# A change to a kernel

A Trainium2 kernel in raw Bass. Each change is traced through the code before it is run; then its result is given, and at the end why.

## The inputs

From the reference program:

~~~python
kernel_name = 'mk_gnn_preln_d1_gnn_r32_4359fb'
_drawn_inputs = setup_inputs
def setup_inputs(seed: int=0):
    np.random.seed(seed)
    _w = jnp.asarray
    def _rec_inputs():
        import jax
        import jax.numpy as jnp
        _gk = jax.random.key(seed)
        x = -0.0003713 + 1 * jax.random.normal(jax.random.fold_in(_gk, 1), (3125, 128), jnp.float32)
        _s = jax.random.randint(jax.random.fold_in(_gk, 2), (25000,), 0, 3125, jnp.int32)
        _d = jax.random.randint(jax.random.fold_in(_gk, 3), (25000,), 0, 3125, jnp.int32)
        _loop = jnp.arange(3125, dtype=jnp.int32)
        src = jnp.concatenate([_s, _d, _loop])
        dst = jnp.concatenate([_d, _s, _loop])
        _o = jnp.argsort(dst, stable=True)
        src = src[_o]
        dst = dst[_o]
        edge_attr_32 = 0.000312547 + 1.00004 * jax.random.normal(jax.random.fold_in(_gk, 11), (53125, 32), jnp.float32)
        return (x, src, dst, edge_attr_32)
    x, src, dst, edge_attr_32 = _rec_inputs()
    def _L0_gnn_setup():
        import jax, jax.numpy as jnp
        import numpy as np
        N = 3125
        E = 15625
        C_IN = 128
        C_OUT = 128
        C_EDGE = 32
        MESSAGE_STEPS = 2
        def _xavier(key, fan_in, fan_out):
            limit = float(np.sqrt(6.0 / (fan_in + fan_out)))
            return jax.random.uniform(key, (fan_in, fan_out), jnp.float32, -limit, limit)
        key = jax.random.key(seed)
        k = jax.random.split(key, 6)
        x = jax.random.normal(k[0], (N, C_IN), jnp.float32)
        edge_index = jax.random.randint(k[1], (2, E), 0, N, jnp.int64)
        edge_attr = jax.random.normal(k[2], (E, C_EDGE), jnp.float32)
        We1 = _xavier(k[3], 2 * C_IN + C_EDGE, C_OUT)
        be1 = jnp.zeros((C_OUT,), jnp.float32)
        We2 = _xavier(k[4], C_OUT, C_OUT)
        be2 = jnp.zeros((C_OUT,), jnp.float32)
        bias = jnp.zeros((C_OUT,), jnp.float32)
        return {'x': x, 'edge_index': edge_index, 'edge_attr': edge_attr, 'We1': We1, 'be1': be1, 'We2': We2, 'be2': be2, 'bias': bias}
    _L0_gnn_all = _L0_gnn_setup()
    _L0_gnn_in = {k: v for k, v in _L0_gnn_all.items() if k in ('We1', 'be1', 'We2', 'be2', 'bias')}
    del _L0_gnn_all
    return {'x': x, 'src': src, 'dst': dst, 'edge_attr_32': edge_attr_32, 'L0_gnn_We1': _L0_gnn_in['We1'], 'L0_gnn_be1': _L0_gnn_in['be1'], 'L0_gnn_We2': _L0_gnn_in['We2'], 'L0_gnn_be2': _L0_gnn_in['be2'], 'L0_gnn_bias': _L0_gnn_in['bias']}
def setup_inputs(seed=0):
    import zlib
    import numpy as np
    out = dict(_drawn_inputs(seed))
    spreads = {'L0_gnn_be1': (0.0, 0.1), 'L0_gnn_be2': (0.0, 0.1), 'L0_gnn_bias': (0.0, 0.1)}
    factors = {}
    for name, (base, spread) in spreads.items():
        noise = np.random.default_rng([zlib.crc32(name.encode()), seed]).standard_normal(out[name].shape)
        drawn = base * np.exp(spread * noise) if base else spread * noise
        out[name] = jnp.asarray(drawn.astype(out[name].dtype))
    for name, factor in factors.items():
        out[name] = (out[name] * factor).astype(out[name].dtype)
    return out
~~~

## The kernel

This version passes the check below. Parts that the changes do not touch are left out, as marked.

~~~python
import concourse.bass as bass
from concourse import mybir
from contextlib import ExitStack
N = 3125
E = 53125
C = 128
CE = 32
STEPS = 2
P = 128
NODE_TILES = -(-N // P)
NP = NODE_TILES * P
TILES = 4
EDGE_GROUP = TILES * P
GROUPS = -(-E // EDGE_GROUP)
EP = GROUPS * EDGE_GROUP
# ... lines 16 to 26 stand in the diff
    ALU = mybir.AluOpType
# ... lines 28 to 34 stand in the diff
    with ctx:
        def sb(name, shape, dt=fp32):
            return ctx.enter_context(nc.sbuf_tensor(name, shape, dt))
        def sem(name):
            return ctx.enter_context(nc.semaphore(name))
        ident = sb("ident", [P, P])
        ones = sb("ones", [P, 1])
        iota_nodes = sb("iota_nodes", [P, NP])
# ... lines 43 to 54 stand in the diff
        mv = sb("mv", [P, NODE_TILES, 2])
        rstd = sb("rstd", [P, NODE_TILES, 1])
        dst_pt = sb("dst_pt", [P, GROUPS, TILES], i32)
# ... lines 58 to 67 stand in the diff
        act_in = sb("act_in", [P, U, TILES, C])
        onehot = sb("onehot", [P, U, TILES, WINDOW])
        dst_f = sb("dst_f", [P, TILES])
        onehot_all = sb("onehot_all", [P, NP])
        bank = [ctx.enter_context(nc.psum_tensor(f"bank{b}", [P, 512], fp32)) for b in range(8)]
        x_in = [sem(f"x_in{b}") for b in range(len(BATCHES))]
        weights_in = sem("weights_in")
        tables_in = sem("tables_in")
        ident_zero = sem("ident_zero")
# ... lines 77 to 86 stand in the diff
        p_prod = sem("p_prod")
        q_prod = sem("q_prod")
        p_staged = sem("p_staged")
        q_staged = sem("q_staged")
        p_stored = [sem(f"p_stored{s}") for s in range(STEPS)]
        q_stored = [sem(f"q_stored{s}") for s in range(STEPS)]
        dve_chain = sem("dve_chain")
        extremes_ready = sem("extremes_ready")
        outside_sum = sem("outside_sum")
        outside_ready = sem("outside_ready")
# ... lines 97 to 100 left out
        gathered = [sem(f"gathered{u}") for u in range(U)]
        onehots_built = sem("onehots_built")
        pre_done = sem("pre_done")
        sum_done = sem("sum_done")
# ... lines 105 to 111 stand in the diff
        gen_onehot = sem("gen_onehot")
        gen_summed = sem("gen_summed")
        gen_added = sem("gen_added")
        gen_group_done = sem("gen_group_done")
# ... lines 116 to 152 stand in the diff
                if not first:
                    sp.wait_ge(onehots_built, done - U + 1)
                sp.dma_start(dst_rows[:, u, :],
                             dst_row[0:1, bass.ds(k * EDGE_GROUP, EDGE_GROUP)].to_broadcast([WINDOW, EDGE_GROUP])
# ... lines 157 to 183 stand in the diff
                    with sp.Fori(1, ITERS) as i:
                        for u in range(U):
                            windowed_group(s, i, u, False)
# ... lines 187 to 196 stand in the diff
            pool.wait_ge(ident_zero, 1)
            nc.gpsimd.affine_select(out=ident[:, :], in_=ident[:, :], compare_op=ALU.not_equal, fill=1.0, base=0,
                                    pattern=[[-1, P]], channel_multiplier=1).then_inc(ident_ready, 1)
            nc.gpsimd.iota(iota_part[:, :], pattern=[[0, 1]], base=0, channel_multiplier=1,
# ... lines 201 to 207 stand in the diff
            for s in range(STEPS):
                nc.gpsimd.memset(msgT[s][:, :], 0.0).then_inc(msg_zero, 1)
            def windowed_group(s, i, u, first):
                if not first:
                    pool.wait_ge(sum_done, s * GROUPS + i * U + u - U + 1)
                pool.wait_ge(idx_in[u], 16 * (s * ITERS + i + 1))
# ... lines 214 to 218 left out
            def general_group(s, g):
                seq = s * GROUPS + g
                pool.wait_ge(gen_in, 48 * (seq + 1))
                pool.sem_inc(groups_started, 1)
                for k, tab in enumerate((p_tab[s], q_tab[s])):
                    for j in range(TILES):
                        nc.gpsimd.indirect_dma_start(gath[:, k, j, :], None, tab,
                                                     bass.IndirectOffsetOnAxis(ap=src_idx[:, k, j:j + 1], axis=0)
# ... lines 227 to 233 stand in the diff
                    with pool.Fori(1, ITERS) as i:
# ... lines 235 to 290 stand in the diff
                    pe.wait_ge(hT0_done, b - 1)
# ... lines 292 to 307 stand in the diff
                pe.wait_ge(onehots_built, done + 1)
                if not first:
                    pe.wait_ge(sum_done, done - U + 1)
                for j in range(TILES):
                    last = nc.tensor.matmul(bank[u][:, j * C:(j + 1) * C], lhs[:, u, j * P:(j + 1) * P], rhs[:, u, :],
                                            start=True, stop=True)
                last.then_inc(pre_done, 1)
            def sum_messages(s, seq, u, first):
                pe.wait_ge(relu_done, seq + 1)
                if not first:
                    pe.wait_ge(msgs_added, seq - MB + 1)
                m = bank[4 + u % MB]
                for j in range(TILES):
                    last = nc.tensor.matmul(m[:, 0:WINDOW], act_in[:, u, j, :], onehot[:, u, j, :],
                                            start=(j == 0), stop=(j == TILES - 1))
                if s == 0:
                    for j in range(TILES):
                        half = onehot[:, u, j, :].bitcast(bf16).rearrange("p (n two) -> p n two", two=2)[:, :, 1]
                        last = nc.tensor.matmul(m[0:1, WINDOW:2 * WINDOW],
# ... lines 327 to 345 stand in the diff
                for j in range(TILES):
                    pe.wait_ge(gen_onehot, seq * TILES + j + 1)
                    for k in range(8):
                        last = nc.tensor.matmul(bank[k][:, 0:CHUNK], act_in[:, 0, j, :],
                                                onehot_all[:, k * CHUNK:(k + 1) * CHUNK], start=True, stop=True)
                    last.then_inc(gen_summed, 1)
                    if s == 0:
                        pe.wait_ge(gen_added, sums_before + 2 * j + 1)
                        for k in range(8):
                            last = nc.tensor.matmul(bank[k][0:1, 0:CHUNK], ones[:, :],
# ... lines 356 to 396 stand in the diff
            def link(ins):
# ... lines 398 to 442 stand in the diff
                dve.wait_ge(dstrow_in[u], 16 * (s * ITERS + i + 1))
                if not first:
                    dve.wait_ge(pre_done, done - U + 1)
                nc.vector.tensor_scalar(lhs[0:WINDOW, u, :], dst_rows[:, u, :],
                                        window_node[:, bass.ds(k, 1)], None, ALU.is_equal)
                if not first:
                    dve.wait_ge(msgs_summed, done - U + 1)
# ... lines 450 to 454 left out
            def add_gathered(s, seq, it, u, first):
                dve.wait_ge(pre_done, seq + 1)
                dve.wait_ge(gathered[u], TILES * 16 * (it + 1))
                if not first:
                    dve.wait_ge(msgs_summed, seq - U + 2)
                nc.vector.tensor_tensor(act_in[:, u, :, :].rearrange("p j c -> p (j c)"), bank[u][:, :],
                                        gath[:, u, :, :].rearrange("p j c -> p (j c)"), ALU.add
                                        ).then_inc(sum_done, 1)
            def add_messages(s, k, seq, u, first):
                base = dve.value_load(base_all[0:1, bass.ds(k, 1)], min_val=0, max_val=N)
                dve.wait_ge(msgs_summed, seq + 1)
                if not first:
                    dve.wait_ge(msgs_added, seq)
                if s == 0:
                    nc.vector.tensor_tensor(deg_one[0:1, bass.ds(base, WINDOW)], deg_one[0:1, bass.ds(base, WINDOW)],
# ... lines 470 to 476 stand in the diff
                        seq = s * GROUPS + i * U + u - 1
                        it = s * ITERS + i - (u < 1)
                        add_gathered(s, seq, it, (u - 1) % U, first and s == 0)
# ... lines 480 to 485 stand in the diff
                dve.wait_ge(gen_gathered, 2 * TILES * 16 * (seq + 1))
                nc.vector.tensor_copy(dst_f[:, :], src_idx[:, 1, :])
                a = act_in[:, 0, :, :].rearrange("p j c -> p (j c)")
                glink(nc.vector.tensor_tensor(a, bank[0][:, :], gath[:, 0, :, :].rearrange("p j c -> p (j c)"),
# ... lines 490 to 494 left out
                for j in range(TILES):
# ... lines 496 to 502 left out
                    last.then_inc(gen_added, 1)
                    dve.wait_ge(gen_added, sums_before + n + 1)
                    if s == 0:
                        dve.wait_ge(gen_summed, sums_before + n + 2)
                        for k in range(8):
                            d = deg_one[0:1, k * CHUNK:(k + 1) * CHUNK]
                            last = nc.vector.tensor_tensor(d, d, bank[k][0:1, 0:CHUNK], ALU.add)
                        last.then_inc(gen_added, 1)
                        dve.wait_ge(gen_added, sums_before + n + 2)
# ... lines 512 to 553 stand in the diff
    from concourse.bass_utils import run_bass_kernel_spmd as run
    def padded(a, rows, fill=0):
        a = np.asarray(a)
        return np.concatenate([a, np.full((rows - a.shape[0], *a.shape[1:]), fill, a.dtype)])
    src = padded(src, EP)
    dst = padded(dst, EP, N)
# ... lines 560 to 567 stand in the diff
        "we1": np.asarray(L0_gnn_We1), "be1": row(L0_gnn_be1), "we2": np.asarray(L0_gnn_We2),
        "be2": row(L0_gnn_be2), "bias": row(L0_gnn_bias),
    }
# ... lines 571 to 578 left out
~~~

## The check

Each version is built for the chip and then run in the instruction-level simulator with its race detector on. The run must end, and the outputs must be finite and agree with the reference within bounds. A version can fail by a data race, a semaphore race, a deadlock, NaN or inf, wrong values, a read of memory that it has not written, or a refusal by the build. The simulator fills memory that was never written with NaN and refuses most reads of bytes that still belong to an earlier tile. The race detector takes semaphore waits and drains, with what follows from them, as order. Queue order serves between TensorE's matmuls and transposes, except in the row-tile case below; on another engine it does not order a compute instruction's write after an earlier compute instruction's read, whatever the distance. It also counts as data races, when nothing orders them, two engines on one PSUM bank and 32-partition quadrant, reads included; two matmuls from different row tiles of one tiling mode into one bank and quadrant; and two Pool instructions in which different Q7 cores both read or both write the same 16 partitions, the cores being counted from each operand's start partition. A wait on an engine's compute instruction covers its earlier compute instructions. Most reads of SBUF or PSUM bytes last written under another tensor's name are refused, padding included.

## Change 1, to the kernel above

~~~diff
--- before.py
+++ after.py
@@ -16,11 +16,14 @@
 WINDOW = 64
 U = 4
 ITERS = GROUPS // U
+LAG = 3
 MB = 2
 BATCH = 4
 BATCHES = [(b, min(BATCH, NODE_TILES - b)) for b in range(0, NODE_TILES, BATCH)]
+K_PRE = WINDOW + CE + 1
 CHUNK = NP // 8
 EPS = 1e-5
+TAIL_TILES = range(ITERS - LAG, NODE_TILES)
 assert GROUPS % U == 0 and NP % 8 == 0 and CHUNK <= 512 and N + WINDOW <= NP
 def gnn_kernel(nc, x, src_groups, dst_groups, dst_row, group_base, edge_t, we1, be1, we2, be2, bias, p_tab, q_tab, out):
     fp32, bf16, i32 = mybir.dt.float32, mybir.dt.bfloat16, mybir.dt.int32
@@ -28,7 +31,6 @@
     ACT = mybir.ActivationFunctionType
     AX = mybir.AxisListType
     x_v = x.rearrange("(t p) c -> p t c", p=P)
-    out_v = out.rearrange("(t p) c -> p t c", p=P)
     p_v = [t.rearrange("(t p) c -> p t c", p=P) for t in p_tab]
     q_v = [t.rearrange("(t p) c -> p t c", p=P) for t in q_tab]
     ctx = ExitStack()
@@ -43,12 +45,13 @@
         iota_part = sb("iota_part", [P, 1])
         w1sd = sb("w1sd", [C, 2, C])
         w2 = sb("w2", [C, C])
-        be1_all = sb("be1_all", [P, C])
         tail_rows = sb("tail_rows", [2, C])
         x_sb = sb("x_sb", [P, NODE_TILES, C])
         norm = sb("norm", [P, NODE_TILES, C])
         stage = sb("stage", [P, NODE_TILES, C])
-        hT = [sb(f"hT{s}", [C, NP]) for s in range(STEPS)]
+        hT = sb("hT", [C, NP])
+        h_tile = sb("h_tile", [C, P])
+        tile_out = sb("tile_out", [P, 2, C])
         msgT = [sb(f"msgT{s}", [C, NP]) for s in range(STEPS)]
         deg_one = sb("deg_one", [2, NP])
         stats = sb("stats", [P, NODE_TILES, 6])
@@ -58,10 +61,12 @@
         rel = sb("rel", [P, GROUPS, TILES])
         base_all = sb("base_all", [P, GROUPS], i32)
         window_node = sb("window_node", [WINDOW, GROUPS])
-        extremes = sb("extremes", [P, 3])
+        first_node = sb("first_node", [P, GROUPS, TILES])
+        early = sb("early", [P, GROUPS, TILES])
+        extremes = sb("extremes", [P, 4])
         outside = sb("outside", [1, 1], i32)
-        lhs = sb("lhs", [WINDOW + CE, U, EDGE_GROUP])
-        rhs = sb("rhs", [WINDOW + CE, U, C])
+        lhs = sb("lhs", [K_PRE, U, EDGE_GROUP])
+        rhs = sb("rhs", [K_PRE, U, C])
         dst_rows = sb("dst_rows", [WINDOW, U, EDGE_GROUP], i32)
         src_idx = sb("src_idx", [P, U, TILES], i32)
         gath = sb("gath", [P, U, TILES, C])
@@ -77,10 +82,10 @@
         ident_ready = sem("ident_ready")
         consts_ready = sem("consts_ready")
         deg_ready = sem("deg_ready")
+        bias_ready = sem("bias_ready")
         msg_zero = sem("msg_zero")
         stats_done = sem("stats_done")
         std_done = sem("std_done")
-        rstd_done = sem("rstd_done")
         norm_done = sem("norm_done")
         transposed = sem("transposed")
         hT0_done = sem("hT0_done")
@@ -105,7 +110,7 @@
         relu_done = sem("relu_done")
         msgs_summed = sem("msgs_summed")
         msgs_added = sem("msgs_added")
-        degs_added = sem("degs_added")
+        gen_link = sem("gen_link")
         gen_in = sem("gen_in")
         gen_gathered = sem("gen_gathered")
         gen_pre = sem("gen_pre")
@@ -116,37 +121,40 @@
         step_done = sem("step_done")
         update_prod = sem("update_prod")
         updated = sem("updated")
-        final_prod = sem("final_prod")
-        final_done = sem("final_done")
+        h_kept = sem("h_kept")
+        tile_prod = sem("tile_prod")
+        tile_staged = sem("tile_staged")
         stored = sem("stored")
         marker = sb("marker", [1, 1])
-        W_DMAS, T_DMAS = 6 + U, 3
+        TABLE_DMAS = [len(BATCHES)] + [NODE_TILES] * (STEPS - 1)
+        W_DMAS, T_DMAS = 4 + 2 * U, 2
         block = ctx.enter_context(nc.Block())
         def outside_flag(eng):
             eng.wait_ge(outside_ready, 1)
-            return eng.value_load(outside[0:1, 0:1], min_val=0, max_val=P)
+            return eng.value_load(outside[0:1, 0:1], min_val=0, max_val=2 * P)
         @block.sync
         def _(sp):
-            for b, (t0, n) in enumerate(BATCHES):
+            def load_x(b, t0, n):
                 sp.dma_start(x_sb[:, t0:t0 + n, :], x_v[:, t0:t0 + n, :]).then_inc(x_in[b], 16)
+            load_x(0, *BATCHES[0])
+            sp.dma_start(dst_pt[:, :, :], dst_groups).then_inc(tables_in, 16)
+            sp.dma_start(base_all[:, :], group_base.to_broadcast([P, GROUPS])).then_inc(tables_in, 16)
+            for b in range(1, len(BATCHES)):
+                load_x(b, *BATCHES[b])
             sp.dma_start(w1sd[:, :, :], we1[0:2 * C, :].rearrange("(k p) c -> p k c", k=2)).then_inc(weights_in, 16)
+            for u in range(U):
+                sp.dma_start(rhs[WINDOW:WINDOW + CE, u, :], we1[2 * C:2 * C + CE, :]).then_inc(weights_in, 16)
+                sp.dma_start(rhs[WINDOW + CE:K_PRE, u, :], be1).then_inc(weights_in, 16)
             sp.dma_start(w2[:, :], we2).then_inc(weights_in, 16)
-            sp.dma_start(be1_all[:, :], be1.to_broadcast([P, C])).then_inc(weights_in, 16)
             sp.dma_start(tail_rows[0:1, :], be2).then_inc(weights_in, 16)
             sp.dma_start(tail_rows[1:2, :], bias).then_inc(weights_in, 16)
-            for u in range(U):
-                sp.dma_start(rhs[WINDOW:WINDOW + CE, u, :], we1[2 * C:2 * C + CE, :]).then_inc(weights_in, 16)
-            sp.dma_start(marker[0:1, 0:1], bias[0:1, 0:1]).then_inc(weights_in, 16)
-            sp.dma_start(dst_pt[:, :, :], dst_groups.rearrange("g p j -> p g j")).then_inc(tables_in, 16)
-            sp.dma_start(base_all[:, :], group_base.to_broadcast([P, GROUPS])).then_inc(tables_in, 16)
-            sp.dma_start(dst_rows[:, 0, 0:1], dst_row[0:1, 0:1].to_broadcast([WINDOW, 1])).then_inc(tables_in, 16)
-            def store_tables(s):
+            def store_tables():
                 for b, (t0, n) in enumerate(BATCHES):
-                    seq = s * len(BATCHES) + b + 1
-                    sp.wait_ge(p_staged, seq)
-                    sp.dma_start(p_v[s][:, t0:t0 + n, :], stage[:, t0:t0 + n, :]).then_inc(p_stored[s], 16)
-                    sp.wait_ge(q_staged, seq)
-                    sp.dma_start(q_v[s][:, t0:t0 + n, :], norm[:, t0:t0 + n, :]).then_inc(q_stored[s], 16)
+                    sp.wait_ge(p_staged, b + 1)
+                    sp.dma_start(p_v[0][:, t0:t0 + n, :], stage[:, t0:t0 + n, :]).then_inc(p_stored[0], 16)
+                for b, (t0, n) in enumerate(BATCHES):
+                    sp.wait_ge(q_staged, b + 1)
+                    sp.dma_start(q_v[0][:, t0:t0 + n, :], norm[:, t0:t0 + n, :]).then_inc(q_stored[0], 16)
             def windowed_group(s, i, u, first):
                 k = i * U + u
                 done = s * GROUPS + k
@@ -157,27 +165,28 @@
                              ).then_inc(dstrow_in[u], 16)
                 if not first:
                     sp.wait_ge(gathered[u], TILES * 16 * (s * ITERS + i))
-                sp.dma_start(src_idx[:, u, :], src_groups[bass.ds(k, 1), :, :].rearrange("g p j -> p (g j)")
+                sp.dma_start(src_idx[:, u, :], src_groups[:, bass.ds(k, 1), :].rearrange("p g j -> p (g j)")
                              ).then_inc(idx_in[u], 16)
                 base = sp.value_load(base_all[0:1, bass.ds(k, 1)], min_val=0, max_val=N)
                 if not first:
                     sp.wait_ge(pre_done, done - U + 1)
                 sp.dma_start(lhs[WINDOW:WINDOW + CE, u, :], edge_t[:, bass.ds(k * EDGE_GROUP, EDGE_GROUP)]
                              ).then_inc(window_in[u], 16)
+                if isinstance(i, int) and u == 0:
+                    sp.wait_ge(q_stored[s], 16 * TABLE_DMAS[s])
                 sp.dma_start(rhs[0:WINDOW, u, :], q_tab[s][bass.ds(base, WINDOW), :]).then_inc(window_in[u], 16)
             def general_group(s, g):
                 seq = s * GROUPS + g
                 sp.wait_ge(gen_group_done, seq + 1)
-                sp.dma_start(src_idx[:, 0, :], src_groups[bass.ds(g, 1), :, :].rearrange("g p j -> p (g j)")
+                sp.dma_start(src_idx[:, 0, :], src_groups[:, bass.ds(g, 1), :].rearrange("p g j -> p (g j)")
                              ).then_inc(gen_in, 16)
-                sp.dma_start(src_idx[:, 1, :], dst_groups[bass.ds(g, 1), :, :].rearrange("g p j -> p (g j)")
+                sp.dma_start(src_idx[:, 1, :], dst_groups[:, bass.ds(g, 1), :].rearrange("p g j -> p (g j)")
                              ).then_inc(gen_in, 16)
                 sp.dma_start(lhs[WINDOW:WINDOW + CE, 0, :], edge_t[:, bass.ds(g * EDGE_GROUP, EDGE_GROUP)]
                              ).then_inc(gen_in, 16)
+            store_tables()
             flag = outside_flag(sp)
             for s in range(STEPS):
-                store_tables(s)
-                sp.wait_ge(q_stored[s], 16 * len(BATCHES))
                 with sp.If(flag == 0):
                     for u in range(U):
                         windowed_group(s, 0, u, s == 0)
@@ -187,10 +196,6 @@
                 with sp.Else():
                     with sp.Fori(0, GROUPS) as g:
                         general_group(s, g)
-            for b, (t0, n) in enumerate(BATCHES):
-                sp.wait_ge(final_done, b + 1)
-                sp.dma_start(out_v[:, t0:t0 + n, :], stage[:, t0:t0 + n, :]).then_inc(stored, 16)
-            sp.wait_ge(stored, 16 * len(BATCHES))
         @block.gpsimd
         def _(pool):
             nc.gpsimd.memset(ident[:, :], 0.0).then_inc(ident_zero, 1)
@@ -201,7 +206,12 @@
                            allow_small_or_imprecise_dtypes=True)
             nc.gpsimd.iota(iota_nodes[:, :], pattern=[[1, NP]], base=0, channel_multiplier=0,
                            allow_small_or_imprecise_dtypes=True)
+            nc.gpsimd.iota(first_node[:, :, :].rearrange("p (i u) j -> p i (u j)", u=U), pattern=[[P, ITERS], [0, U * TILES]],
+                           base=-(LAG - 1) * P, channel_multiplier=0, allow_small_or_imprecise_dtypes=True)
             nc.gpsimd.memset(ones[:, :], 1.0).then_inc(consts_ready, 1)
+            pool.wait_ge(consts_ready, 1)
+            nc.gpsimd.memset(lhs[WINDOW + CE:K_PRE, :, :], 1.0).then_inc(bias_ready, 1)
+            pool.wait_ge(bias_ready, 1)
             nc.gpsimd.memset(deg_one[:, :], 1.0).then_inc(deg_ready, 1)
             pool.wait_ge(deg_ready, 1)
             nc.gpsimd.memset(deg_one[0:1, :], 0.0).then_inc(msg_zero, 1)
@@ -227,7 +237,7 @@
                                                      ).then_inc(gen_gathered, 16)
             flag = outside_flag(pool)
             for s in range(STEPS):
-                pool.wait_ge(p_stored[s], 16 * len(BATCHES))
+                pool.wait_ge(p_stored[s], 16 * TABLE_DMAS[s])
                 with pool.If(flag == 0):
                     for u in range(U):
                         windowed_group(s, 0, u, s == 0)
@@ -235,56 +245,88 @@
                         for u in range(U):
                             windowed_group(s, i, u, False)
                 with pool.Else():
-                    pool.wait_ge(q_stored[s], 16 * len(BATCHES))
+                    pool.wait_ge(q_stored[s], 16 * TABLE_DMAS[s])
                     with pool.Fori(0, GROUPS) as g:
                         general_group(s, g)
         @block.scalar
         def _(act):
-            act.wait_ge(stats_done, 1)
-            nc.scalar.activation(rstd[:, :, :], mv[:, :, 1:2], ACT.Sqrt).then_inc(std_done, 1)
-            def stage_p(s, b, t0, n):
-                act.wait_ge(p_prod, s * len(BATCHES) + b + 1)
-                if s >= 1 and b == 0:
-                    act.wait_ge(p_stored[s - 1], 16 * len(BATCHES))
-                nc.scalar.activation(stage[:, t0:t0 + n, :],
-                                     bank[b % 2][:, 0:n * C].rearrange("p (t c) -> p t c", c=C), ACT.Copy
-                                     ).then_inc(p_staged, 1)
+            def stage_table(b, t0, n, banks, prod, staged, to):
+                act.wait_ge(prod, b + 1)
+                nc.scalar.activation(to[:, t0:t0 + n, :],
+                                     bank[banks + b % 2][:, 0:n * C].rearrange("p (t c) -> p t c", c=C), ACT.Copy
+                                     ).then_inc(staged, 1)
+            def root(b, t0, n):
+                act.wait_ge(stats_done, b + 1)
+                nc.scalar.activation(rstd[:, t0:t0 + n, :], mv[:, t0:t0 + n, 1:2], ACT.Sqrt).then_inc(std_done, 1)
+            root(0, *BATCHES[0])
+            root(1, *BATCHES[1])
             for b, (t0, n) in enumerate(BATCHES):
+                if b + 2 < len(BATCHES):
+                    root(b + 2, *BATCHES[b + 2])
                 act.wait_ge(transposed, b + 1)
-                nc.scalar.activation(hT[0][:, t0 * P:(t0 + n) * P], bank[4 + b % 2][:, 0:n * P], ACT.Relu
+                nc.scalar.activation(hT[:, t0 * P:(t0 + n) * P], bank[4 + b % 2][:, 0:n * P], ACT.Relu
                                      ).then_inc(hT0_done, 1)
                 if b >= 1:
-                    stage_p(0, b - 1, *BATCHES[b - 1])
-            stage_p(0, len(BATCHES) - 1, *BATCHES[-1])
-            def relu_group(s, i, u, first):
-                done = s * GROUPS + i * U + u
-                act.wait_ge(sum_done, done + 1)
+                    stage_table(b - 1, *BATCHES[b - 1], 0, p_prod, p_staged, stage)
+            stage_table(len(BATCHES) - 1, *BATCHES[-1], 0, p_prod, p_staged, stage)
+            for b, (t0, n) in enumerate(BATCHES):
+                stage_table(b, t0, n, 2, q_prod, q_staged, norm)
+            def relu_group(s, i, u):
+                act.wait_ge(sum_done, s * GROUPS + i * U + u + 1)
                 nc.scalar.activation(act_in[:, u, :, :], act_in[:, u, :, :], ACT.Relu).then_inc(relu_done, 1)
+            def send_tile(s, t, first):
+                seq = s * NODE_TILES + t
+                act.wait_ge(tile_prod, seq + 1)
+                if s < STEPS - 1:
+                    if not first:
+                        act.wait_ge(p_stored[s + 1], 16 * t)
+                        act.wait_ge(q_stored[s + 1], 16 * t)
+                    nc.scalar.activation(tile_out[:, :, :], bank[7][:, 0:2 * C].rearrange("p (k c) -> p k c", k=2),
+                                         ACT.Copy).then_inc(tile_staged, 1)
+                    act.wait_ge(tile_staged, seq + 1)
+                    act.dma_start(p_tab[s + 1][bass.ds(t * P, P), :], tile_out[:, 0, :]).then_inc(p_stored[s + 1], 16)
+                    act.dma_start(q_tab[s + 1][bass.ds(t * P, P), :], tile_out[:, 1, :]).then_inc(q_stored[s + 1], 16)
+                else:
+                    if not first:
+                        act.wait_ge(stored, 16 * t)
+                    nc.scalar.activation(tile_out[:, 0, :], bank[7][:, 0:C], ACT.Copy).then_inc(tile_staged, 1)
+                    act.wait_ge(tile_staged, seq + 1)
+                    act.dma_start(out[bass.ds(t * P, P), :], tile_out[:, 0, :]).then_inc(stored, 16)
+            def windowed_iteration(s, i, tile, first_tile=False):
+                for u in range(U):
+                    if u == U - 1 and tile:
+                        send_tile(s, i - LAG, first_tile)
+                    relu_group(s, i, u)
             flag = outside_flag(act)
             for s in range(STEPS):
-                if s >= 1:
-                    for b, (t0, n) in enumerate(BATCHES):
-                        stage_p(s, b, t0, n)
                 with act.If(flag == 0):
-                    with act.Fori(0, ITERS) as i:
-                        for u in range(U):
-                            relu_group(s, i, u, False)
+                    with act.Fori(0, LAG) as i:
+                        windowed_iteration(s, i, False)
+                    windowed_iteration(s, LAG, True, True)
+                    with act.Fori(LAG + 1, ITERS) as i:
+                        windowed_iteration(s, i, True)
+                    for t in TAIL_TILES:
+                        send_tile(s, t, False)
                 with act.Else():
-                    act.wait_ge(gen_group_done, 1)
+                    send_tile(s, 0, True)
+                    with act.Fori(1, NODE_TILES) as t:
+                        send_tile(s, t, False)
+                if s < STEPS - 1:
+                    act.wait_ge(p_stored[s + 1], 16 * NODE_TILES)
+                    act.wait_ge(q_stored[s + 1], 16 * NODE_TILES)
+            act.wait_ge(stored, 16 * NODE_TILES)
         @block.tensor
         def _(pe):
             pe.wait_ge(ident_ready, 1)
-            pe.wait_ge(weights_in, 16 * W_DMAS)
-            def project(s, b, t0, n):
-                seq = s * len(BATCHES) + b
-                for which, prod, staged in ((0, p_prod, p_staged), (1, q_prod, q_staged)):
-                    if b >= 2:
-                        pe.wait_ge(staged, seq - 1)
-                    for j in range(n):
-                        t = t0 + j
-                        last = nc.tensor.matmul(bank[2 * which + b % 2][:, j * C:(j + 1) * C],
-                                                hT[s][:, t * P:(t + 1) * P], w1sd[:, which, :], start=True, stop=True)
-                    last.then_inc(prod, 1)
+            pe.wait_ge(consts_ready, 1)
+            def project(which, b, t0, n, prod, staged):
+                if b >= 2:
+                    pe.wait_ge(staged, b - 1)
+                for j in range(n):
+                    t = t0 + j
+                    last = nc.tensor.matmul(bank[2 * which + b % 2][:, j * C:(j + 1) * C],
+                                            hT[:, t * P:(t + 1) * P], w1sd[:, which, :], start=True, stop=True)
+                last.then_inc(prod, 1)
             def transpose(b, t0, n):
                 pe.wait_ge(norm_done, b + 1)
                 if b >= 2:
@@ -292,16 +334,20 @@
                 for j in range(n):
                     last = nc.tensor.transpose(bank[4 + b % 2][:, j * P:(j + 1) * P], norm[:, t0 + j, :], ident[:, :])
                 last.then_inc(transposed, 1)
-            pe.wait_ge(extremes_ready, 1)
-            nc.tensor.matmul(bank[7][0:1, 0:1], extremes[:, 2:3], ones[:, :], start=True, stop=True
-                             ).then_inc(outside_sum, 1)
             for b, (t0, n) in enumerate(BATCHES):
                 transpose(b, t0, n)
+                if b == 1:
+                    pe.wait_ge(extremes_ready, 1)
+                    nc.tensor.matmul(bank[7][0:1, 0:1], extremes[:, 3:4], ones[:, :], start=True, stop=True
+                                     ).then_inc(outside_sum, 1)
+                    pe.wait_ge(weights_in, 16 * W_DMAS)
                 if b >= 1:
                     pe.wait_ge(hT0_done, b)
-                    project(0, b - 1, *BATCHES[b - 1])
+                    project(0, b - 1, *BATCHES[b - 1], p_prod, p_staged)
             pe.wait_ge(hT0_done, len(BATCHES))
-            project(0, len(BATCHES) - 1, *BATCHES[-1])
+            project(0, len(BATCHES) - 1, *BATCHES[-1], p_prod, p_staged)
+            for b, (t0, n) in enumerate(BATCHES):
+                project(1, b, t0, n, q_prod, q_staged)
             def pre_activation(s, i, u, first):
                 done = s * GROUPS + i * U + u
                 pe.wait_ge(window_in[u], 32 * (s * ITERS + i + 1))
@@ -327,19 +373,46 @@
                                                 ones[:, :].bitcast(bf16)[:, 1:2], half,
                                                 start=(j == 0), stop=(j == TILES - 1))
                 last.then_inc(msgs_summed, 1)
-            def windowed_iteration(s, i, first):
+            def update_tile(s, t, first):
+                nodes = bass.ds(t * P, P)
+                if not first:
+                    pe.wait_ge(updated, s * NODE_TILES + t)
+                rows = 1 if s < STEPS - 1 else 2
+                nc.tensor.matmul(bank[6][:, 0:P], w2[:, :], msgT[s][:, nodes], start=True, stop=False)
+                nc.tensor.matmul(bank[6][:, 0:P], tail_rows[0:rows, :], deg_one[0:rows, nodes],
+                                 start=False, stop=True).then_inc(update_prod, 1)
+            def finish_tile(s, t, first):
+                seq = s * NODE_TILES + t
+                pe.wait_ge(updated, seq + 1)
+                if not first:
+                    pe.wait_ge(tile_staged, seq)
+                if s < STEPS - 1:
+                    last = nc.tensor.matmul(bank[7][:, 0:2 * C], h_tile[:, :],
+                                            w1sd[:, :, :].rearrange("p k c -> p (k c)"), start=True, stop=True)
+                else:
+                    nc.tensor.matmul(bank[7][:, 0:C], h_tile[:, :], ident[:, :], start=True, stop=False)
+                    last = nc.tensor.matmul(bank[7][:, 0:C], ident[:, :],
+                                            x_sb[:, bass.ds(t, 1), :].rearrange("p t c -> p (t c)"),
+                                            start=False, stop=True)
+                last.then_inc(tile_prod, 1)
+            def windowed_iteration(s, i, first, tile, first_tile=False):
                 for u in range(U):
+                    if u == U - 1 and tile:
+                        pe.wait_ge(msgs_added, s * GROUPS + i * U)
+                        update_tile(s, i - LAG, first_tile and s == 0)
                     pre_activation(s, i, u, first and s == 0)
                     if u >= 2 or not first:
                         seq = s * GROUPS + i * U + u - 2
                         sum_messages(s, seq, (u - 2) % U, first and s == 0 and u - 2 < MB)
+                if tile:
+                    finish_tile(s, i - LAG, first_tile and s == 0)
             def general_group(s, g):
                 seq = s * GROUPS + g
                 pe.wait_ge(gen_in, 48 * (seq + 1))
                 for j in range(TILES):
                     last = nc.tensor.matmul(bank[0][:, j * C:(j + 1) * C],
-                                            lhs[WINDOW:WINDOW + CE, 0, j * P:(j + 1) * P],
-                                            rhs[WINDOW:WINDOW + CE, 0, :], start=True, stop=True)
+                                            lhs[WINDOW:K_PRE, 0, j * P:(j + 1) * P],
+                                            rhs[WINDOW:K_PRE, 0, :], start=True, stop=True)
                 last.then_inc(gen_pre, 1)
                 per_group = TILES * (2 if s == 0 else 1)
                 sums_before = g * per_group + (0 if s == 0 else 2 * TILES * GROUPS)
@@ -356,41 +429,32 @@
                                                     onehot_all[:, k * CHUNK:(k + 1) * CHUNK], start=True, stop=True)
                         last.then_inc(gen_summed, 1)
             flag = outside_flag(pe)
+            pe.wait_ge(bias_ready, 1)
+            pe.wait_ge(p_staged, len(BATCHES))
+            pe.wait_ge(q_staged, len(BATCHES))
             for s in range(STEPS):
                 with pe.If(flag == 0):
-                    pe.wait_ge(p_staged, (s + 1) * len(BATCHES))
-                    pe.wait_ge(q_staged, (s + 1) * len(BATCHES))
-                    windowed_iteration(s, 0, True)
-                    with pe.Fori(1, ITERS) as i:
-                        windowed_iteration(s, i, False)
-                    for seq in (GROUPS - 2, GROUPS - 1):
-                        sum_messages(s, s * GROUPS + seq, seq % U, False)
+                    windowed_iteration(s, 0, True, False)
+                    with pe.Fori(1, LAG) as i:
+                        windowed_iteration(s, i, False, False)
+                    windowed_iteration(s, LAG, False, True, True)
+                    with pe.Fori(LAG + 1, ITERS) as i:
+                        windowed_iteration(s, i, False, True)
+                    for k in (GROUPS - 2, GROUPS - 1):
+                        sum_messages(s, s * GROUPS + k, k % U, False)
+                    pe.wait_ge(msgs_added, (s + 1) * GROUPS)
+                    for t in TAIL_TILES:
+                        update_tile(s, t, False)
+                        finish_tile(s, t, False)
                 with pe.Else():
-                    pe.wait_ge(p_staged, (s + 1) * len(BATCHES))
-                    pe.wait_ge(q_staged, (s + 1) * len(BATCHES))
                     with pe.Fori(0, GROUPS) as g:
                         general_group(s, g)
-                pe.wait_ge(step_done, s + 1)
-                if s == 0:
-                    for k in range(8):
-                        nc.tensor.matmul(bank[k][:, 0:CHUNK], w2[:, :], msgT[0][:, k * CHUNK:(k + 1) * CHUNK],
-                                         start=True, stop=False)
-                        nc.tensor.matmul(bank[k][:, 0:CHUNK], tail_rows[0:1, :],
-                                         deg_one[0:1, k * CHUNK:(k + 1) * CHUNK],
-                                         start=False, stop=True).then_inc(update_prod, 1)
-                    for b, (t0, n) in enumerate(BATCHES):
-                        pe.wait_ge(updated, 8)
-                        project(1, b, t0, n)
-            for b, (t0, n) in enumerate(BATCHES):
-                if b >= 4:
-                    pe.wait_ge(final_done, b - 3)
-                for j in range(n):
-                    o = bank[b % 4][:, j * C:(j + 1) * C]
-                    nodes = slice((t0 + j) * P, (t0 + j + 1) * P)
-                    nc.tensor.matmul(o, hT[1][:, nodes], ident[:, :], start=True, stop=False)
-                    nc.tensor.matmul(o, msgT[1][:, nodes], w2[:, :], start=False, stop=False)
-                    last = nc.tensor.matmul(o, deg_one[:, nodes], tail_rows[:, :], start=False, stop=True)
-                last.then_inc(final_prod, 1)
+                    pe.wait_ge(step_done, s + 1)
+                    update_tile(s, 0, s == 0)
+                    finish_tile(s, 0, s == 0)
+                    with pe.Fori(1, NODE_TILES) as t:
+                        update_tile(s, t, False)
+                        finish_tile(s, t, False)
         @block.vector
         def _(dve):
             chain = [0]
@@ -398,45 +462,48 @@
                 chain[0] += 1
                 ins.then_inc(dve_chain, 1)
                 dve.wait_ge(dve_chain, chain[0])
-            dve.wait_ge(tables_in, 16 * T_DMAS)
-            dve.wait_ge(consts_ready, 1)
-            link(nc.vector.tensor_tensor(rel[:, :, :], dst_pt[:, :, :],
-                                         base_all[:, :].unsqueeze(2).to_broadcast([P, GROUPS, TILES]), ALU.subtract))
-            nc.vector.tensor_scalar(window_node[:, :], base_all[0:WINDOW, :], iota_part[0:WINDOW, :], None, ALU.add)
-            nc.vector.tensor_reduce(extremes[:, 0:1], rel[:, :, :].rearrange("p g j -> p (g j)"), AX.X, ALU.max)
-            link(nc.vector.tensor_reduce(extremes[:, 1:2], rel[:, :, :].rearrange("p g j -> p (g j)"), AX.X, ALU.min))
-            link(nc.vector.tensor_scalar(extremes[:, 1:2], extremes[:, 1:2], 0.0, None, ALU.is_lt))
-            nc.vector.scalar_tensor_tensor(extremes[:, 2:3], extremes[:, 0:1], float(WINDOW - 1), extremes[:, 1:2],
-                                           ALU.is_gt, ALU.add).then_inc(extremes_ready, 1)
-            for b, (t0, n) in enumerate(BATCHES):
+            def tile_stats(b, t0, n):
                 dve.wait_ge(x_in[b], 16)
                 for t in range(t0, t0 + n):
                     last = nc.vector.bn_stats(stats[:, t, :], x_sb[:, t, :])
-            link(last)
-            dve.wait_ge(outside_sum, 1)
-            nc.vector.tensor_copy(outside[:, :], bank[7][0:1, 0:1]).then_inc(outside_ready, 1)
-            for t in range(NODE_TILES):
-                last = nc.vector.bn_aggr(mv[:, t, :], stats[:, t, :])
-            link(last)
-            nc.vector.tensor_scalar(mv[:, :, 1:2], mv[:, :, 1:2], EPS, None, ALU.add).then_inc(stats_done, 1)
-            dve.wait_ge(std_done, 1)
-            link(nc.vector.reciprocal(rstd[:, :, :], rstd[:, :, :]))
-            for b, (t0, n) in enumerate(BATCHES):
+                link(last)
+                for t in range(t0, t0 + n):
+                    last = nc.vector.bn_aggr(mv[:, t, :], stats[:, t, :])
+                link(last)
+                nc.vector.tensor_scalar(mv[:, t0:t0 + n, 1:2], mv[:, t0:t0 + n, 1:2], EPS, None, ALU.add
+                                        ).then_inc(stats_done, 1)
+            def normalize(b, t0, n):
+                dve.wait_ge(std_done, b + 1)
+                link(nc.vector.reciprocal(rstd[:, t0:t0 + n, :], rstd[:, t0:t0 + n, :]))
                 for t in range(t0, t0 + n):
                     last = nc.vector.tensor_scalar(norm[:, t, :], x_sb[:, t, :], mv[:, t, 0:1], rstd[:, t, :],
                                                    ALU.subtract, ALU.mult)
                 last.then_inc(norm_done, 1)
-            def stage_q(s):
-                for b, (t0, n) in enumerate(BATCHES):
-                    dve.wait_ge(q_prod, s * len(BATCHES) + b + 1)
-                    if s >= 1 and b == 0:
-                        dve.wait_ge(q_stored[s - 1], 16 * len(BATCHES))
-                    if s == 0:
-                        dve.wait_ge(transposed, b + 1)
-                    nc.vector.tensor_tensor(norm[:, t0:t0 + n, :],
-                                            bank[2 + b % 2][:, 0:n * C].rearrange("p (t c) -> p t c", c=C),
-                                            be1_all[:, :].unsqueeze(1).to_broadcast([P, n, C]), ALU.add
-                                            ).then_inc(q_staged, 1)
+            def check_edges():
+                flat = lambda a: a[:, :, :].rearrange("p g j -> p (g j)")
+                dve.wait_ge(tables_in, 16 * T_DMAS)
+                dve.wait_ge(consts_ready, 1)
+                nc.vector.tensor_tensor(rel[:, :, :], dst_pt[:, :, :],
+                                        base_all[:, :].unsqueeze(2).to_broadcast([P, GROUPS, TILES]), ALU.subtract)
+                nc.vector.tensor_scalar(window_node[:, :], base_all[0:WINDOW, :], iota_part[0:WINDOW, :], None,
+                                        ALU.add)
+                link(nc.vector.tensor_tensor(flat(early), flat(dst_pt), flat(first_node), ALU.is_lt))
+                nc.vector.tensor_reduce(extremes[:, 0:1], flat(rel), AX.X, ALU.max)
+                nc.vector.tensor_reduce(extremes[:, 1:2], flat(rel), AX.X, ALU.min)
+                link(nc.vector.tensor_reduce(extremes[:, 2:3], flat(early), AX.X, ALU.max))
+                link(nc.vector.scalar_tensor_tensor(extremes[:, 2:3], extremes[:, 1:2], 0.0, extremes[:, 2:3],
+                                                    ALU.is_lt, ALU.add))
+                nc.vector.scalar_tensor_tensor(extremes[:, 3:4], extremes[:, 0:1], float(WINDOW - 1),
+                                               extremes[:, 2:3], ALU.is_gt, ALU.add).then_inc(extremes_ready, 1)
+            tile_stats(0, *BATCHES[0])
+            for b, (t0, n) in enumerate(BATCHES):
+                if b + 1 < len(BATCHES):
+                    tile_stats(b + 1, *BATCHES[b + 1])
+                normalize(b, t0, n)
+                if b == 1:
+                    check_edges()
+            dve.wait_ge(outside_sum, 1)
+            nc.vector.tensor_copy(outside[:, :], bank[7][0:1, 0:1]).then_inc(outside_ready, 1)
             def build_onehots(s, i, u, first):
                 k = i * U + u
                 done = s * GROUPS + k
@@ -470,7 +537,23 @@
                                             bank[4 + u % MB][0:1, WINDOW:2 * WINDOW], ALU.add)
                 nc.vector.tensor_tensor(msgT[s][:, bass.ds(base, WINDOW)], msgT[s][:, bass.ds(base, WINDOW)],
                                         bank[4 + u % MB][:, 0:WINDOW], ALU.add).then_inc(msgs_added, 1)
-            def windowed_iteration(s, i, first):
+            def update_h(s, t, first):
+                seq = s * NODE_TILES + t
+                nodes = bass.ds(t * P, P)
+                dve.wait_ge(update_prod, seq + 1)
+                if not first:
+                    dve.wait_ge(tile_prod, seq)
+                    dve.wait_ge(h_kept, min(seq, NODE_TILES) if isinstance(seq, int) else seq if s == 0 else NODE_TILES)
+                if s < STEPS - 1:
+                    nc.vector.tensor_tensor(h_tile[:, :], hT[:, nodes], bank[6][:, 0:P], ALU.add
+                                            ).then_inc(updated, 1)
+                    dve.wait_ge(updated, seq + 1)
+                    nc.vector.tensor_scalar(hT[:, nodes], h_tile[:, :], 1.0, None, ALU.mult
+                                            ).then_inc(h_kept, 1)
+                else:
+                    nc.vector.tensor_tensor(h_tile[:, :], hT[:, nodes], bank[6][:, 0:P], ALU.add
+                                            ).then_inc(updated, 1)
+            def windowed_iteration(s, i, first, tile, first_tile=False):
                 for u in range(U):
                     build_onehots(s, i, u, first and s == 0)
                     if u >= 1 or not first:
@@ -480,6 +563,8 @@
                     if u >= 3 or not first:
                         k = i * U + u - 3
                         add_messages(s, k, s * GROUPS + k, (u - 3) % U, first and s == 0 and u == 3)
+                if tile:
+                    update_h(s, i - LAG, first_tile and s == 0)
             def general_group(s, g):
                 seq = s * GROUPS + g
                 dve.wait_ge(gen_pre, seq + 1)
@@ -512,42 +597,34 @@
                 nc.vector.memset(marker[:, :], 0.0).then_inc(gen_group_done, 1)
             links = [0]
             def glink(ins, s, g):
-                ins.then_inc(degs_added, 1)
+                ins.then_inc(gen_link, 1)
                 links[0] = links[0] % 3 + 1
-                dve.wait_ge(degs_added, 3 * (s * GROUPS + g) + links[0])
+                dve.wait_ge(gen_link, 3 * (s * GROUPS + g) + links[0])
             flag = outside_flag(dve)
             dve.wait_ge(msg_zero, 1 + STEPS)
             for s in range(STEPS):
-                stage_q(s)
                 with dve.If(flag == 0):
-                    windowed_iteration(s, 0, True)
-                    with dve.Fori(1, ITERS) as i:
-                        windowed_iteration(s, i, False)
-                    last_group = s * GROUPS + GROUPS - 1
-                    add_gathered(s, last_group, s * ITERS + ITERS - 1, U - 1, False)
+                    windowed_iteration(s, 0, True, False)
+                    with dve.Fori(1, LAG) as i:
+                        windowed_iteration(s, i, False, False)
+                    windowed_iteration(s, LAG, False, True, True)
+                    with dve.Fori(LAG + 1, ITERS) as i:
+                        windowed_iteration(s, i, False, True)
+                    add_gathered(s, s * GROUPS + GROUPS - 1, s * ITERS + ITERS - 1, U - 1, False)
                     for k in range(GROUPS - 3, GROUPS):
                         add_messages(s, k, s * GROUPS + k, k % U, False)
-                    dve.wait_ge(msgs_added, (s + 1) * GROUPS)
+                    for t in TAIL_TILES:
+                        update_h(s, t, False)
                 with dve.Else():
                     if s == 0:
                         nc.vector.memset(marker[:, :], 0.0).then_inc(gen_group_done, 1)
                     with dve.Fori(0, GROUPS) as g:
                         general_group(s, g)
                     dve.wait_ge(gen_group_done, (s + 1) * GROUPS + 1)
-                nc.vector.memset(marker[:, :], 0.0).then_inc(step_done, 1)
-                if s == 0:
-                    for k in range(8):
-                        nodes = slice(k * CHUNK, (k + 1) * CHUNK)
-                        dve.wait_ge(update_prod, k + 1)
-                        nc.vector.tensor_tensor(hT[1][:, nodes], hT[0][:, nodes], bank[k][:, 0:CHUNK], ALU.add
-                                                ).then_inc(updated, 1)
-            for b, (t0, n) in enumerate(BATCHES):
-                dve.wait_ge(final_prod, b + 1)
-                if b == 0:
-                    dve.wait_ge(p_stored[STEPS - 1], 16 * len(BATCHES))
-                nc.vector.tensor_tensor(stage[:, t0:t0 + n, :],
-                                        bank[b % 4][:, 0:n * C].rearrange("p (t c) -> p t c", c=C),
-                                        x_sb[:, t0:t0 + n, :], ALU.add).then_inc(final_done, 1)
+                    nc.vector.memset(marker[:, :], 0.0).then_inc(step_done, 1)
+                    update_h(s, 0, s == 0)
+                    with dve.Fori(1, NODE_TILES) as t:
+                        update_h(s, t, False)
 def kernel(x, src, dst, edge_attr_32, L0_gnn_We1, L0_gnn_be1, L0_gnn_We2, L0_gnn_be2, L0_gnn_bias):
     import numpy as np
     import concourse.bacc as bacc
@@ -560,8 +637,8 @@
     row = lambda a: np.asarray(a).reshape(1, -1)
     arrays = {
         "x": padded(x, NP),
-        "src_groups": np.ascontiguousarray(src.reshape(GROUPS, TILES, P).transpose(0, 2, 1)),
-        "dst_groups": np.ascontiguousarray(dst.reshape(GROUPS, TILES, P).transpose(0, 2, 1)),
+        "src_groups": np.ascontiguousarray(src.reshape(GROUPS, TILES, P).transpose(2, 0, 1)),
+        "dst_groups": np.ascontiguousarray(dst.reshape(GROUPS, TILES, P).transpose(2, 0, 1)),
         "dst_row": row(dst),
         "group_base": row(dst[::EDGE_GROUP].copy()),
         "edge_t": np.ascontiguousarray(padded(edge_attr_32, EP).T),
~~~

### Trace

1. The hunks, in order.
   - Constants: `LAG = 3`, `K_PRE = 97`, `TAIL_TILES`.
   - Buffers: one `hT`; new `h_tile`, `tile_out`, `first_node`, `early`; `extremes` has 4 columns; `lhs` and `rhs` have 97 partitions; `be1_all` goes.
   - Semaphores: `bias_ready`, `gen_link`, `h_kept`, `tile_prod`, `tile_staged` come; `rstd_done`, `degs_added`, `final_prod`, `final_done` go.
   - SP: reordered loads, new `W_DMAS`/`T_DMAS`, step 0 table stores only, transposed index layouts.
   - Pool: iota of `first_node`, memset of `lhs[96:97]`.
   - ACT: per-batch `root`, `stage_table`, `send_tile` with its own DMAs.
   - PE: p then q projection, `update_tile` (bank 6), `finish_tile` (bank 7).
   - DVE: per-batch statistics, `check_edges`, `update_h`.
   - Host: transposes to (2, 0, 1).

2. Counts. NODE_TILES = 25, NP = 3200, GROUPS = 104, ITERS = 26, and there are 7 batches. `TAIL_TILES` is 23, 24. Iteration 3 handles tile 0 and `Fori(LAG + 1, ITERS)` handles tiles 1 to 22, so all 25 tiles are covered once. Weight DMAs are w1sd, 8 for rhs, w2 and 2 tail rows: 12 = 4 + 2U. Table DMAs are two. The new buffers add about 5 KB, and dropping one `hT` frees 12.8 KB.

3. Pool. Is `memset(lhs[WINDOW + CE:K_PRE, :, :], 1.0)` at partition 96 in conflict with the full-height iotas, since cores count from the start partition? `pool.wait_ge(consts_ready, 1)` precedes it and `pool.wait_ge(bias_ready, 1)` follows it. That also covers the `first_node` iota for DVE, which waits on `consts_ready`. The ones row is read by PE only after `pe.wait_ge(bias_ready, 1)`; be1 lands in `rhs[96:97]` under `weights_in`. Rows 0-63 are DVE's and 64-95 the DMA's, so nothing overlaps row 96.

4. Prologue cycle check. DVE does stats 0, stats 1, normalize 0 (std_done 1), stats 2, normalize 1, `check_edges`. ACT does root 0, root 1, root 2 (needs stats_done 3), then hT batch 0. DVE reaches stats 2 needing only std_done 1, so this runs. PE after transpose 1 waits `extremes_ready`, which needs only SP, Pool and DVE work beyond ACT's root 0 and root 1. Project b-1 needs hT0_done b; at b = 3 it needs p_staged 1, issued by ACT at b = 1. Last trip: project 6 needs hT0_done 7 and p_staged 5. No circle appears.

5. `norm` is overwritten by q on ACT. Could a transpose still read it? The ACT copy waits `q_prod`, a PE instruction after all transposes, and a wait covers earlier ones. In `check_edges` each dependent result sits behind `link`, including the in-place `extremes[:, 2:3]`. In `normalize` the reciprocal is linked, and the mean column is linked through `bn_aggr`.

6. Does bank reuse collide when the main loop begins? PE waits p_staged 7 and q_staged 7 before banks 0-3, and hT0_done 7 was waited for banks 4 and 5. Bank 7 held the outside count; DVE copied it before `update_h`, and the first bank 7 write follows `updated` 1. By the Trainium skill's PSUM page any two engines on one bank and quadrant collide, so this order matters and it is present.

7. Does tile t = i - 3 read `msgT` while DVE still writes it? PE waits `msgs_added >= s * GROUPS + i * U`, so all groups before iteration i are in. Later groups write from their base. `first_node` is 128(i - 2), and `early` flags any dst below it. With the flag zero, those windows begin at or past tile i - 3's end. The tail waits all 104. `deg_one` is added before `msgT` on DVE, so the same wait covers it. The windows stay below 3125 + 64 = 3189.

8. Is the flag zero? Edges per node average 17, hence about 30 nodes a group and 120 an iteration. At i = 25 the base is near 3012 against 2944. The spread of the cumulative degree is several nodes, so the margin of 68 suffices. Were it violated, the other branch would compute the same result from `step_done`.

9. Main loop by hand, i = 3, s = 0. PE at u = 3 waits msgs_added 12. DVE adds group 11 at u = 2, which needs msgs_summed 12; PE sums group 11 at u = 1 after relu_done 12; ACT does that after sum_done 12, from DVE at u = 0. PE then issues update, pre 15 and sum 13 (relu 14, done by ACT before `send_tile`). DVE at u = 3 adds group 12, then `update_h` raises `updated` 1; PE finishes, ACT sends, then relu 15 waits for DVE in i = 4. Relu 15 is needed only by PE at u = 1 of i = 4. Iteration 25 ends the same way, with ACT's last relu fed by DVE's trailing `add_gathered`. The circle does not close.

10. Tile buffers. `h_tile` is rewritten after `tile_prod` seq (PE has read it) and `h_kept` seq (DVE has copied it). The copy into `hT` follows `dve.wait_ge(updated, seq + 1)`, closing read-before-write on DVE. Bank 6 is rewritten after `updated`, bank 7 after `tile_staged`. `tile_out` is rewritten after `p_stored` and `q_stored` reach 16t, when exactly t transfers have been issued, so no partial sum satisfies it. For s = 1, t = 0, ACT has already waited 16·25 on both. At s = 1 `h_kept` is waited at 25, its final value.

11. Step 1 table reads: Pool waits `p_stored[1]` 400, and SP waits `q_stored[1]` 400 at i = 0, u = 0, ahead of all rhs DMAs on its queue. ACT's sends need PE's finishes, which precede PE's step 1 waits. So no hang.

12. Values. `update_tile` gives w2ᵀ·msgT plus be2·deg, with bias added only in step 1, as before. `finish_tile` gives h·[w1s|w1d] in 256 columns, or hᵀ through `ident` plus x. The be1 addition moves from q into the ones row of every edge. K = 97 operands on `lhs` and `rhs` match. The K = 128 and K = 1 matmuls in bank 6 use different tiling modes.

13. Legality. Does a new operand break an engine's rules? `update_h` has one PSUM input. ACT issues plain DMAs from SBUF. `lhs[64:97]` starts at 64, an allowed row position. The dynamic slices stay within 25 tiles.

14. Forecast: no fault found. The riskiest new access is PE's read of `msgT` for tile i - 3 beside later window additions, closed by `pe.wait_ge(msgs_added, s * GROUPS + i * U)` with the `first_node` test. A pass is expected; residual risk lies in lines left out.

Verdict before the run: it passes the check (chance of passing: 82 in 100).

### Result

The version passed the check.

## Why change 1 passed

A near version failed with a data race:

~~~text
RaceCondition: Serialization hazard (Pool instruction with Q7 core 6 writing SBUF partitions 96-111 then Pool instruction with Q7 core 0 writing SBUF partitions 96-111): the earlier instruction is Pool instruction #11 and engine Pool is only synchronized with Pool instructions through #5 when the current instruction issues; two Q7 cores both reading, or both writing, the same 16 SBUF partitions at the same time can corrupt data and hang the Pool engine (seen on trn2 hardware). Make the Pool engine wait for the earlier instruction's completion before it issues the current one.
Earlier instruction:
[cut]
~~~

From that version to this one:

~~~diff
--- before.py
+++ after.py
@@ -122,4 +122,5 @@
         update_prod = sem("update_prod")
         updated = sem("updated")
+        h_kept = sem("h_kept")
         tile_prod = sem("tile_prod")
         tile_staged = sem("tile_staged")
@@ -209,5 +210,7 @@
                            base=-(LAG - 1) * P, channel_multiplier=0, allow_small_or_imprecise_dtypes=True)
             nc.gpsimd.memset(ones[:, :], 1.0).then_inc(consts_ready, 1)
+            pool.wait_ge(consts_ready, 1)
             nc.gpsimd.memset(lhs[WINDOW + CE:K_PRE, :, :], 1.0).then_inc(bias_ready, 1)
+            pool.wait_ge(bias_ready, 1)
             nc.gpsimd.memset(deg_one[:, :], 1.0).then_inc(deg_ready, 1)
             pool.wait_ge(deg_ready, 1)
@@ -541,9 +544,11 @@
                 if not first:
                     dve.wait_ge(tile_prod, seq)
+                    dve.wait_ge(h_kept, min(seq, NODE_TILES) if isinstance(seq, int) else seq if s == 0 else NODE_TILES)
                 if s < STEPS - 1:
                     nc.vector.tensor_tensor(h_tile[:, :], hT[:, nodes], bank[6][:, 0:P], ALU.add
                                             ).then_inc(updated, 1)
                     dve.wait_ge(updated, seq + 1)
-                    nc.vector.tensor_copy(hT[:, nodes], h_tile[:, :])
+                    nc.vector.tensor_scalar(hT[:, nodes], h_tile[:, :], 1.0, None, ALU.mult
+                                            ).then_inc(h_kept, 1)
                 else:
                     nc.vector.tensor_tensor(h_tile[:, :], hT[:, nodes], bank[6][:, 0:P], ALU.add
~~~

The riskiest addition is the Pool write `nc.gpsimd.memset(lhs[WINDOW + CE:K_PRE, :, :], 1.0)`. WINDOW + CE is 96, and in a Pool compute instruction the Q7 cores count from the operand's start partition. Core 0 therefore serves partitions 96-111 in this memset. In the full-height Pool instructions just before it, such as the `first_node` iota and the `ones` memset, core 6 serves those partitions.

The rule, stated in the check and in the message, is that two cores must not both write the same 16 partitions without a wait between them. The Trainium skill's page on the GPSIMD engine adds that consecutive Pool instructions are no barrier between cores.

`pool.wait_ge(consts_ready, 1)` supplies the order. The `ones` memset raises `consts_ready`, and a wait on it covers the earlier Pool work.

The near version had the memset without that wait. Its message gives core 6 writing 96-111, then core 0 writing 96-111, with Pool synchronized only through #5 while the earlier instruction is #11. The later instruction is likely the `lhs` memset. The earlier one is likely the `ones` memset or an iota, since the message is cut before naming it.

The added wait on `bias_ready` cannot order that pair, as it comes after both. The later full-height `msgT` memsets also stand behind the `deg_ready` wait.

On a chip. No chip run of this version is shown, and a pass in the simulator leaves that open.

The trace in hindsight. The forecast was right, and step 3 decided it: it asked whether the partition-96 memset clashes with the full-height iotas, and closed that with the `consts_ready` wait, the line whose absence fits the near version's message. Step 14 ranked the `msgT` read as riskiest; the near run failed at the Pool memset instead.

One false detail: step 12 says "The K = 128 and K = 1 matmuls in bank 6". K = 1 holds only for step 0; `rows = 1 if s < STEPS - 1 else 2` makes it 2 in step 1.

The pass settles, for the simulator, the doubts about prologue deadlock, bank reuse and tile-buffer reuse. Step 8's margin, 3012 against 2944, is an estimate from average degree, and its remark on the other branch is not shown to have been run.

To carry over. When a Pool memset starting at a non-zero partition is added beside full-height Pool writes, count the Q7 cores from each operand's start and check for a completion wait between the two wherever different cores write the same 16 partitions.
